# A change to a kernel

A Trainium2 kernel in raw Bass. Each change is traced through the code before it is run; then its result is given, and at the end why.

## The inputs

The reference program's inputs, by name, type and shape:

~~~text
x: float32 [1250, 1024]
src: int32 [40000]
dst: int32 [40000]
L0_gnn_rms_w: float32 [1024]
L0_gnn_W_down: float32 [1024, 256]
L0_gnn_Wl: float32 [256, 256]
L0_gnn_Wr: float32 [256, 256]
L0_gnn_att: float32 [4, 64]
L0_gnn_W_up: float32 [256, 1024]
L0_mix_Wq: float32 [1024, 1024]
L0_mix_bq: float32 [1024]
L0_mix_Wk: float32 [1024, 1024]
L0_mix_bk: float32 [1024]
L0_mix_Wv: float32 [1024, 1024]
L0_mix_bv: float32 [1024]
L0_mix_Wo: float32 [1024, 1024]
L0_mix_bo: float32 [1024]
L0_ffn_gate_w: float32 [512, 1024]
L0_ffn_up_w: float32 [512, 1024]
L0_ffn_down_w: float32 [1024, 512]
L0_ffn_s_in: float32 [1]
L0_ffn_s_in_down: float32 [1]
~~~

## The kernel

This version passes the check below. Parts that the changes do not touch are left out, as marked.

~~~python
import math
from contextlib import ExitStack
import concourse.bass as bass
from concourse import mybir
ALU = mybir.AluOpType
ACT = mybir.ActivationFunctionType
AX = mybir.AxisListType
F32 = mybir.dt.float32
BF16 = mybir.dt.bfloat16
I32 = mybir.dt.int32
U8 = mybir.dt.uint8
U16 = mybir.dt.uint16
P = 128
N = 1250
E = 40000
D = 1024
HID = 256
H = 4
DH = HID // H
MR = DH + 1
HR = DH + 2
SLOPE = 0.2
ROW = H * HR
I = 512
C = 10
EARLY = 6
NC = 128
NP = NC * C
LAST_ROWS = N - NC * (C - 1)
EP = 125
KB = D // P
R = 6
# ... lines 33 to 37 left out
DG_HI, DG_LO = 40, 32
TC = E // EP
# ... lines 40 to 46 left out
QB = 16
SCALE = (D // 16) ** -0.5
EXPONENT = 0x7F800000
CELL, MIDDLE = 0xFFE0, 0x0010
BINADE, HALF_BIT = 0x7F80, 0x0040
# ... lines 52 to 61 stand in the diff
    (3, 1, 4, (-2, 9), (0, 2)), (4, 0, 0, (-1, 0), (1, 2)), (3, 0, 5, (-1, 1), (0, 2)), (4, 1, 1, (-1, 1), (1, 0)),
    (7, 1, 4, (0, 0), (3, 0)), (6, 0, 1, (0, 1), (2, 0)), (7, 0, 6, (1, 0), (3, 0)), (5, 0, 0, (1, 0), (2, 2)),
    (8, 1, 1, (2, 0), (5, 0)), (8, 0, 0, (3, 0), (4, 1)), (9, 1, 0, (4, 0), (5, 1)), (9, 0, 0, (5, 0), (6, 1)),
# ... lines 65 to 67 left out
FROM_HIGH = [(h, m) for h in range(2) for m in (*HIGH, *LOW)]
FROM_LOW = [(0, m) for m in LOW] + [(1, m) for m in LOW] + [(0, m) for m in HIGH] + [(1, m) for m in HIGH]
ORDER = {"p": FROM_HIGH, "kv": FROM_LOW, "t1": FROM_LOW,
# ... lines 71 to 81 left out
ROUNDS = rounds()
LAST = len(ROUNDS) - 1
LAST_OF = [g for g, (_, _, _, _, last) in enumerate(ROUNDS) if last]
GATHERED = [sum(ROUNDS[i][2] for i in range(g % 4, g + 1, 4)) for g in range(LAST + 1)]
def product_groups():
# ... lines 87 to 93 stand in the diff
                g.append(("p0c", 0, "dve"))
            g.append((kind, i, eng))
    g += [("bias", 0, "dve"), ("bias", 1, "dve")] + [("base", i, "act") for i in range(2 * EARLY)]
    return g
def gps_layer(nc, x, src, dst, rms_w, w_down, wl, wr, att, w_up, wq, bq, wk_t, bk, wv_t, bv,
              wo_t, bo, gate_w, up_w, down_w, s_in, s_in_down, out):
    groups = product_groups()
    index_of = {(k, i): n for n, (k, i, _) in enumerate(groups)}
    taken = []
    count = {"act": 0, "dve": 0}
    for _, _, e in groups:
        count[e] += 1
        taken.append(count[e])
    with ExitStack() as ctx:
# ... lines 108 to 111 left out
        def sem(name):
            return ctx.enter_context(nc.semaphore(name))
        msg_table = nc.dram_tensor("msg_table", (NP, ROW), F32, kind="Internal").ap()
# ... lines 115 to 117 left out
        xr_table = nc.dram_tensor("xr_table", (NP, H * MR), F32, kind="Internal").ap()
# ... lines 119 to 124 left out
        bv_bc = big_b[:, KB * D:KB * D + D]
        bk_bc = big_b[:, KB * D + D:KB * D + 2 * D]
# ... lines 127 to 131 left out
        hid_t = big_a[:, 3072:3072 + 2 * NP].rearrange("p (k n) -> p k n", k=2)
        wslot = [sb(f"wslot{i}", [P, KB * HALF]) for i in range(2)]
        xr_sb = sb("xr_sb", [NC, C, H * MR])
# ... lines 135 to 139 left out
        xg_mem = round_mem[:, 0:4752]
        m_mem = round_mem[:, 4752:7872]
        acc_sb = sb("acc_sb", [NC, C, ROW])
# ... lines 143 to 147 left out
        far_col = sb("far_col", [NC, 1])
        att_sb = sb("att_sb", [P, H, DH])
        watt = sb("watt", [P, 4, H])
# ... lines 151 to 155 left out
        node_pi = sb("node_pi", [NC, C], I32)
# ... lines 157 to 160 left out
        rrms = sb("rrms", [NC, C])
# ... lines 162 to 175 left out
        tot = sb("tot", [DG_HI, 1])
        top_first = sb("top_first", [NC, C, H])
        colsum2 = sb("colsum2", [P, KB, 2])
        tick = sb("tick", [P, 2])
        blk_max_1 = sb("blk_max_1", [P, 256])
        flags = sb("flags", [P, 2])
        flags_all = sb("flags_all", [P, 2])
        flags_i = sb("flags_i", [P, 2], I32)
        acc = ps("acc", [P, 4, HALF])
        turned = ps("turned", [P, 4 * HALF])
        tp = turned[:, 0:2 * HALF].rearrange("p (a n) -> p a n", a=2)
        tpb = turned[:, 2 * HALF:].bitcast(BF16).rearrange("p (a n) -> p a n", a=2)
        receiver = turned[0:NC, 0:H * MR].rearrange("p (h d) -> p h d", d=MR)
        m4 = turned[0:NC, 4 * HALF - R * H * MR:].rearrange("p (j h d) -> p j h d", j=R, d=MR)
# ... lines 190 to 193 left out
        src_copied = sem("src_copied")
        csr_out, csr_in, key_in = sem("csr_out"), sem("csr_in"), sem("key_in")
# ... lines 196 to 201 stand in the diff
        table_out = sem("table_out")
        vb_in = sem("vb_in")
        bo_in = sem("bo_in")
# ... lines 205 to 211 left out
        pool_const = sem("pool_const")
# ... lines 213 to 217 left out
        wd_scaled, watt_done = sem("wd_scaled"), sem("watt_done")
        xt_tp, xt_taken = sem("xt_tp"), sem("xt_taken")
        digits_done, hist_read = sem("digits_done"), sem("hist_read")
        tot_done, off_done, csr_done = sem("tot_done"), sem("off_done"), sem("csr_done")
        flag_in, flag_all = sem("flag_in"), sem("flag_all")
        order_done, over_done = sem("order_done"), sem("over_done")
# ... lines 224 to 229 left out
        acc_full = sem("acc_full")
        acc_taken = {"act": sem("acc_taken_act"), "dve": sem("acc_taken_dve")}
# ... lines 232 to 250 left out
        base = xhat
# ... lines 252 to 271 left out
        gnn_out = [xr_sb[:, c, 0:HID] for c in range(C)]
        running = [acc_sb[:, c, 0:H * MR] for c in range(C)]
        gnn_nat = [acc_sb[:, c, 0:HID] for c in range(C)]
        y_scaled = [acc_sb[:, :, :].rearrange("p c f -> p (c f)")[:, i * D:(i + 1) * D] for i in range(2)]
        wgu_sb = wslot[1][:, :].bitcast(BF16).rearrange("p (k d) -> p k d", k=KB)
        wdn_sb = wslot[0][:, 0:4 * I].bitcast(BF16).rearrange("p (k d) -> p k d", k=4)
        wup_sb = wslot[0][:, 4 * I:4 * I + 2 * D].rearrange("p (k d) -> p k d", k=2)
# ... lines 279 to 285 stand in the diff
        row_junk = m_mem[:, 0:NP // 4].bitcast(BF16)
        dst_i = m_mem[0:EP, 320:320 + TC].bitcast(I32)
        digit = m_mem[0:EP, 640:640 + 2 * TC].bitcast(I32).rearrange("p (a t) -> p a t", a=2)
        digit_f = xg_mem[0:EP, 2 * R * ROW + D:2 * R * ROW + D + TC].bitcast(BF16).rearrange("p (a t) -> p a t", a=2)
        iota_i = m_mem[0:NC, 1280:1280 + 64].bitcast(I32)
        iota_f = m_mem[0:NC, 1344:1344 + 64]
        iota_pairs = m_mem[0:EP, 2688:2688 + DG_HI].bitcast(BF16).rearrange("p (a b) -> p a b", b=2)
        hist = m_mem[0:DG_HI, 1440:1472]
        hist_inc = m_mem[0:DG_HI, 1472:1504]
        hist_exc = m_mem[0:DG_HI, 1504:1536]
# ... lines 296 to 302 left out
        rank_f = m_mem[0:NC, 1940:1940 + C]
        rank_i = m_mem[0:NC, 1950:1950 + C].bitcast(I32)
# ... lines 305 to 317 left out
        before = m_mem[0:EP, 1600:1600 + EP]
# ... lines 319 to 324 left out
        near_i = over[:, 24:24 + R].bitcast(I32)
        near_f, mine, none_f = (over[:, 30 + 6 * i:30 + 6 * i + R] for i in range(3))
        idx_over = over[:, 50:50 + R].bitcast(I32)
        slot_f = over[:, 60:60 + R]
# ... lines 329 to 334 stand in the diff
                   for a, b in ((wslot[1][0:EP, 0:hot_hi], wslot[1][0:EP, hot_hi:hot_hi + hot_lo]),
                                (xr_sb[0:EP, :, :].rearrange("p c f -> p (c f)")[:, 0:hot_hi], big_a[0:EP, 5632:5632 + hot_lo]))]
# ... lines 337 to 355 left out
        def user_ahead(c, h):
            b, at = bank_of[c, h], x2_made.index((c, h))
# ... lines 358 to 372 left out
        def _(sp):
# ... lines 374 to 392 left out
            sp.dma_start(s_in_bc[:, 0:1], s_in.rearrange("(a b) -> a b", a=1).to_broadcast([P, 1])).then_inc(consts_in, 16)
            sp.dma_start(s_in_bc[:, 1:2], s_in_down.rearrange("(a b) -> a b", a=1).to_broadcast([P, 1])).then_inc(consts_in, 16)
# ... lines 395 to 397 left out
            def store(q):
                sp.wait_ge(wq_done, q + 1)
                to = gu_dram[q * 2 * P:(q + 1) * 2 * P, :] if q < 4 else dn_dram[(q - 4) * 4 * P:(q - 3) * 4 * P, :]
                j = 2 if q < 4 else 4
                sp.dma_start(to.rearrange("(j p) d -> p j d", p=P),
                             steps_of[q].rearrange("p (j d) -> p j d", j=j)).then_inc(wt_out[q // 2], 16)
            sp.wait_ge(key_done, 1)
            sp.dma_start(csr_dram[1].rearrange("(a b) -> a b", a=DG_HI), hist).then_inc(csr_out, 16)
            sp.dma_start(csr_dram[2].rearrange("(a b) -> a b", a=DG_HI), key).then_inc(csr_out, 16)
            sp.wait_ge(csr_out, 32)
            with nc.allow_non_contiguous_dma(reason="one value per node"):
# ... lines 409 to 427 stand in the diff
            for q in range(2, 4):
                store(q)
            sp.wait_ge(w_quantized, 2)
# ... lines 431 to 443 stand in the diff
                    sp.wait_ge(p0_summed, KB)
                sp.dma_start(view(n), uses[n][1]).then_inc(w_in[n % 2], 16)
                if n == 8:
                    sp.wait_ge(acc_taken["dve"], taken[index_of["kv", 15]])
                    sp.dma_start(bias_bc, bo.rearrange("(a d) -> a d", a=1).to_broadcast([P, D])).then_inc(bo_in, 16)
            sp.wait_ge(acc_full, read_by[10])
# ... lines 450 to 456 left out
            sp.wait_ge(acc_full, index_of["bias", 1] + 1)
            for c in range(C - 1):
                sp.dma_start(base[:, c, :], x[c * NC:(c + 1) * NC, :]).then_inc(x_in[c], 16)
            sp.wait_ge(mul_done, LAST + 1)
# ... lines 461 to 473 left out
        def _(pool):
            steps = [0]
            def step(ins):
                steps[0] += 1
                ins.then_inc(pool_step, 1)
                pool.wait_ge(pool_step, steps[0])
# ... lines 480 to 492 left out
            step(nc.gpsimd.affine_select(out=ident[:], in_=ident[:], compare_op=ALU.not_equal, fill=1.0,
                                         base=0, pattern=[[-1, P]], channel_multiplier=1))
# ... lines 495 to 503 left out
            nc.gpsimd.memset(xhat[:, C - 1, :], 0.0).then_inc(pool_const, 1)
            nc.gpsimd.memset(acc_sb[:], 1.0).then_inc(pool_const, 1)
            nc.gpsimd.iota(key_node_i, pattern=[[1, DG_LO]], base=0, channel_multiplier=DG_LO).then_inc(pool_const, 1)
            step(nc.gpsimd.memset(far_col[:], 0.0))
            nc.gpsimd.affine_select(out=far_col[:], in_=far_col[:], compare_op=ALU.is_gt, fill=FAR, base=LAST_ROWS,
                                    pattern=[[0, 1]], channel_multiplier=-1).then_inc(pool_const, 1)
            nc.gpsimd.memset(tick[:], 1.0).then_inc(over_tick, 1)
# ... lines 511 to 514 left out
            pool.wait_ge(pool_const, 10)
# ... lines 516 to 518 left out
            pool.wait_ge(stats_done, C + 1)
            nc.gpsimd.tensor_tensor(rrms[:], small[:], minus_half[:], ALU.pow).then_inc(rstd_done, 1)
            pool.wait_ge(flag_in, 1)
# ... lines 522 to 535 stand in the diff
                pool.wait_ge(sort_count, 1)
                nc.gpsimd.iota(is_node.bitcast(I32), pattern=[[1, N]], base=0, channel_multiplier=0).then_inc(sort_const, 1)
                nc.gpsimd.memset(before, 1.0).then_inc(sort_const, 1)
                pool.wait_ge(sort_const, 2)
                nc.gpsimd.affine_select(out=before, in_=before, compare_op=ALU.is_gt, fill=0.0, base=0,
# ... lines 541 to 543 left out
                pool.dma_start(is_node, csr_dram[0, 0:N].unsqueeze(0).to_broadcast([EP, N])).then_inc(sort_row, 16)
                pool.wait_ge(sort_place, 1)
                pool.wait_ge(sort_src, 16)
                with pool.Fori(0, TC) as t:
                    nc.gpsimd.tensor_copy(place_1i, place_i[:, bass.ds(t, 1)]).then_inc(sort_pick, 1)
                    nc.gpsimd.tensor_copy(src_1i, src_i[:, bass.ds(t, 1)]).then_inc(sort_pick, 1)
                    pool.wait_ge(sort_pick, 2 * t + 2)
# ... lines 551 to 567 stand in the diff
                pool.wait_ge(wq_done, 6)
                with pool.Fori(0, rounds_over) as r:
                    for c in range(C):
                        pool.wait_ge(over_tick, r * (2 * C) + (2 * c + 1))
                        pool.wait_ge(over_edge, r * C + (c + 1))
                        nc.gpsimd.tensor_tensor(tick[:, 1:2], tick[:, 1:2], tick[:, 1:2], ALU.mult).then_inc(over_tick, 1)
                        pool.indirect_dma_start(near_i, None, src_table, bass.IndirectOffsetOnAxis(edge_i, 1)).then_inc(over_near, 16)
                        pool.wait_ge(over_tick, r * (2 * C) + (2 * c + 2))
                        pool.wait_ge(over_idx, r * C + (c + 1))
                        nc.gpsimd.tensor_tensor(tick[:, 1:2], tick[:, 1:2], tick[:, 1:2], ALU.mult).then_inc(over_tick, 1)
                        for j in range(R):
                            pool.indirect_dma_start(xg_over[:, j, :], None, msg_table,
                                                    bass.IndirectOffsetOnAxis(idx_over[:, j:j + 1], 0)).then_inc(over_xg, 16)
# ... lines 581 to 585 left out
            def rescale(g):
                c, _, n, _, _ = ROUNDS[g]
# ... lines 588 to 622 left out
        def _(pe):
            done = [0]
            def group(kind, i, products, behind=None):
                n = index_of[kind, i]
                assert n == done[0]
                done[0] += 1
                if n >= 4:
                    pe.wait_ge(acc_taken[groups[n - 4][2]], taken[n - 4])
                for nth, (o, a, b, first, last) in enumerate(products):
                    if behind and nth == behind[0]:
                        pe.wait_ge(behind[1], behind[2])
                    if first is None:
                        mm = nc.tensor.transpose(o(acc[:, n % 4, :]), a, b)
                    else:
                        mm = nc.tensor.matmul(o(acc[:, n % 4, :]), a, b, start=first, stop=last)
                mm.then_inc(acc_full, 1)
            def count_receivers(q):
                pe.wait_ge(digits_done, q + 1)
                hi, lo = one_hot[q % 2]
                for t in range(TP):
                    mm = nc.tensor.matmul(hist_ps, hi[:, t // 2, :, t % 2], lo[:, t // 2, :, t % 2],
                                          start=(q == 0 and t == 0), stop=(q == PIECES - 1 and t == TP - 1))
                mm.then_inc(hist_read, 1)
            pe.wait_ge(pool_const, 1)
            def turn_rows(c):
                pe.wait_ge(xhat_done, c + 1)
                for h in range(2):
# ... lines 650 to 652 left out
                    for k in range(4):
                        kk = 4 * h + k
                        mm = nc.tensor.transpose(tp[:, h, k * NC:(k + 1) * NC], xhat[:, c, kk * P:(kk + 1) * P],
                                                 ident[0:NC, 0:NC])
                    mm.then_inc(xt_tp, 1)
            for c in range(3):
                turn_rows(c)
            for n in range(5):
# ... lines 661 to 663 left out
                for m in range(2):
                    group("hid", 2 * n + m, [(lambda a: a[:, 0:NH2], wd_sb[:, k, m * P:(m + 1) * P],
                                              xhat_t[:, k, n * NH2:(n + 1) * NH2], k == 0, k == KB - 1)
# ... lines 667 to 686 stand in the diff
                with pe.If(unordered > 0):
                    pe.wait_ge(sort_const, 3)
                    pe.wait_ge(sort_count, 2)
                    for i in range(2):
                        mm = nc.tensor.matmul(tp[0:EP, i, :], before, place_of[:, i * HALF:(i + 1) * HALF], start=True, stop=True)
                    mm.then_inc(sort_sum, 1)
                    pe.wait_ge(sort_part, 1)
                    nc.tensor.matmul(tp[0:EP, 0, 0:N - 2 * HALF], before, place_of[:, 2 * HALF:N], start=True, stop=True).then_inc(sort_sum, 1)
# ... lines 695 to 786 left out
            def gate_up(c):
# ... lines 788 to 792 left out
                for h in range(2):
                    for k in range(KB):
                        mm = nc.tensor.matmul(acc[0:NC, 2 + h, :], q_t[c % 2][:, k, 0:NC], wgu_sb[:, k, h * HALF:(h + 1) * HALF],
                                              start=(k == 0), stop=(k == KB - 1))
                mm.then_inc(gu_full, 1)
            def down(c):
# ... lines 799 to 803 left out
                for k in range(4):
                    mm = nc.tensor.transpose(tpb[:, 1, k * P:k * P + NC], h_bf[c % 2][:, k * P:(k + 1) * P], identb[0:NC, 0:NC])
# ... lines 806 to 813 left out
                for h in range(2):
                    for k in range(4):
                        mm = nc.tensor.matmul(tp[0:NC, h, :], h_t[c % 2][:, k, 0:NC], wdn_sb[:, k, h * HALF:(h + 1) * HALF],
                                              start=(k == 0), stop=(k == 3))
                mm.then_inc(down_full, 1)
# ... lines 819 to 822 left out
            for k in range(-1, C + 2):
# ... lines 824 to 829 left out
                if 0 <= k + 1 < C:
                    gate_up(k + 1)
# ... lines 832 to 845 stand in the diff
        @block.scalar
        def _(act):
            steps = [0]
            def step(ins):
                steps[0] += 1
                ins.then_inc(act_step, 1)
                act.wait_ge(act_step, steps[0])
            def normalize(c):
                act.wait_ge(rstd2_done, squared.index(c) + 1)
# ... lines 855 to 857 left out
                nc.scalar.activation(ln2[c % 2], base[:, c, :], ACT.Identity, scale=rstd[:, c:c + 1],
                                     bias=less_mean[:, c:c + 1]).then_inc(ln2_done, 1)
            def take_attention(c):
                act.wait_ge(gt_tp, c + 1)
                nc.scalar.copy(gnn_tr[:, :, c * NC:(c + 1) * NC],
                               tp[:, c % 2, 0:2 * NC].rearrange("p (k n) -> p k n", k=2)).then_inc(gt_taken, 1)
            def take(n):
                kind, i, _ = groups[n]
                act.wait_ge(acc_full, n + 1)
                a = acc[:, n % 4, :]
                t = acc_taken["act"]
                if kind == "hid":
                    nn, mm = divmod(i, 2)
                    nc.scalar.copy(hid_t[:, mm, nn * NH2:(nn + 1) * NH2], a[:, 0:NH2]).then_inc(t, 1)
                elif kind == "lr":
                    if i == 0:
                        act.wait_ge(rstd_done, C + 1)
                        act.wait_ge(pool_const, 10)
                    nc.scalar.activation(acc_sb[:, i, :].rearrange("p (h d) -> p h d", d=HR)[:, :, 1:MR],
                                         a[0:NC, 0:HID].rearrange("p (h d) -> p h d", d=DH), ACT.Copy, scale=rrms[:, i:i + 1])
# ... lines 878 to 891 stand in the diff
                elif kind == "t1":
                    h, m = ORDER["t1"][i]
                    nc.scalar.copy(mat_b[:, m, h * HALF:(h + 1) * HALF], a).then_inc(t, 1)
                elif kind == "base":
                    c, h = ORDER["base"][i]
                    act.wait_ge(acc_full, index_of["base", ORDER["base"].index((c, 1))] + 1)
                    nc.scalar.copy(base_at[c][:, 4 * h:4 * h + 4, :], a.rearrange("p (k n) -> p k n", k=4)).then_inc(t, 1)
                elif kind == "t2":
                    to, nb = ORDER["t2"][i]
                    nc.scalar.activation(mat_a[:, to, nb * HALF:(nb + 1) * HALF], a, ACT.Copy, scale=SCALE).then_inc(t, 1)
            def take_rows(c):
                for h in range(2):
                    act.wait_ge(xt_tp, 2 * c + h + 1)
                    nc.scalar.copy(xhat_t[:, 4 * h:4 * h + 4, c * NC:(c + 1) * NC],
                                   tp[:, h, 0:4 * NC].rearrange("p (k n) -> p k n", k=4)).then_inc(xt_taken, 1)
# ... lines 907 to 910 left out
            for k in range(KB):
                nc.scalar.activation(wd_sb[:, k, :], wd_sb[:, k, :], ACT.Copy, scale=rms_col[:, k:k + 1]).then_inc(wd_scaled, 1)
            take_rows(2)
            for n in range(5):
                for m in range(2):
                    take(index_of["hid", 2 * n + m])
# ... lines 917 to 934 stand in the diff
                    for h in range(2):
                        ins = nc.scalar.activation(row_junk, xhat_t[:, i - 3, h * (NP // 2):(h + 1) * (NP // 2)], ACT.Identity,
                                                   accum_out=colsum2[:, i - 3, h:h + 1])
                        ins.then_inc(colsum2_done, 1)
                        act.wait_ge(colsum2_done, 2 * (i - 3) + h + 1)
            act.wait_ge(order_done, 2)
            rounds_over = act.value_load(flags_i[0:1, 1:2], min_val=0, max_val=E)
            with act.If(rounds_over > 0):
                with act.Fori(0, rounds_over) as r:
                    for c in range(C):
                        act.wait_ge(over_z, r * C + (c + 1))
                        nc.scalar.activation(pz[:, 0], z[:, 0], ACT.Exp, scale=-1.0).then_inc(over_e, 1)
                act.wait_ge(over_done, 1)
            for g, (c, _, slots, first, _) in enumerate(ROUNDS):
# ... lines 949 to 951 left out
                for h in range(H):
                    ins = nc.scalar.activation(pz[:, g % 2, 0:slots + 1, h], z[:, g % 3, 0:slots + 1, h], ACT.Exp, scale=-1.0,
                                               bias=z[:, (g + 1) % 3, top_slot(g + 1), h:h + 1])
                ins.then_inc(e_done, 1)
                act.wait_ge(e_done, g + 1)
                for h in range(H):
# ... lines 958 to 961 left out
                    for j in range(slots):
                        ins = nc.scalar.activation(to[:, :, j], xg[g % 4][:, j, h * HR + 1:(h + 1) * HR], ACT.Copy, scale=pz[:, g % 2, j, h:h + 1])
# ... lines 964 to 1027 left out
        def _(dve):
            steps = [0]
            def step(ins):
                steps[0] += 1
                ins.then_inc(dve_step, 1)
                dve.wait_ge(dve_step, steps[0])
# ... lines 1034 to 1099 left out
            nc.vector.tensor_scalar(flags[0:EP, 0:1], flags[0:EP, 0:1], 0.0, None, ALU.is_lt).then_inc(flag_in, 1)
# ... lines 1101 to 1104 left out
            def one_hots(q):
                if q >= 2:
                    dve.wait_ge(hist_read, q - 1)
                for i, w in enumerate((DG_HI, DG_LO)):
                    ins = nc.vector.tensor_tensor(one_hot[q % 2][i],
                                                  digit_f[:, i, q * TP:(q + 1) * TP].rearrange("p (t b) -> p t b", b=2)
                                                  .unsqueeze(2).to_broadcast([EP, TP // 2, w, 2]),
                                                  iota_pairs[:, 0:w, :].unsqueeze(1).to_broadcast([EP, TP // 2, w, 2]), ALU.is_equal)
                ins.then_inc(digits_done, 1)
            for q in range(2):
                one_hots(q)
            def weight_max(n):
# ... lines 1117 to 1130 stand in the diff
                step(scales(blk_max[n][:, :], gs[:, n:n + 1], (sc8, inv), (e, magic)))
            def piece(q):
                n, i = divmod(q, 2)
                if q >= 1:
                    dve.wait_ge(wq_done, q)
                inv, sc8 = (f[:, i * 128:(i + 1) * 128] for f in w_factors[n][0:2])
                quantized(wslot[n % 2][:, i * 2 * D:(i + 1) * 2 * D], steps_of[q], (sc8, inv), cells, steps_of[q],
                          D if n < 2 else I).then_inc(wq_done, 1)
# ... lines 1139 to 1146 left out
            step(nc.vector.tensor_tensor(wt.rearrange("p (a h d) -> p a h d", a=4, h=H),
                                         wlr_sb.rearrange("p k (a h d) -> p (k a) h d", a=2, h=H),
                                         att4.unsqueeze(1).to_broadcast([P, 4, H, DH]), ALU.mult))
# ... lines 1150 to 1175 stand in the diff
            step(nc.vector.tensor_reduce(flags[0:NC, 1:2], rank_f, AX.X, ALU.max))
# ... lines 1177 to 1195 stand in the diff
                dve.wait_ge(sort_const, 3)
                nc.vector.tensor_copy(node_row, is_node.bitcast(I32)).then_inc(sort_dve, 1)
# ... lines 1198 to 1200 left out
                with dve.Fori(0, TC) as t:
                    nc.vector.tensor_scalar(is_node, node_row, dst_col[:, bass.ds(t, 1)], None, ALU.is_equal).then_inc(sort_dve, 1)
# ... lines 1203 to 1214 left out
                with dve.Fori(0, TC) as t:
                    begun = 2 * TC + 3
# ... lines 1217 to 1228 left out
            def take(n):
                kind, i, _ = groups[n]
                dve.wait_ge(acc_full, n + 1)
                a = acc[:, n % 4, :]
                t = acc_taken["dve"]
                if kind in ORDER:
                    h, m = ORDER[kind][i]
                    cols = slice(h * HALF, (h + 1) * HALF)
                if kind == "p0c":
                    step(nc.vector.tensor_scalar(p0_sb[:], a[:, 0:KB], -2.0, None, ALU.mult))
                    nc.vector.scalar_tensor_tensor(p0_sb[:], bv_col[:], float(N), p0_sb[:], ALU.mult, ALU.add).then_inc(t, 1)
                elif kind == "p":
                    dve.wait_ge(vb_in, 32)
                    nc.vector.scalar_tensor_tensor(mat_b[:, m, cols], bv_bc[:, cols], colsum[:, m:m + 1], a,
                                                   ALU.mult, ALU.add).then_inc(t, 1)
                elif kind == "kv":
                    nc.vector.scalar_tensor_tensor(mat_a[:, m, cols], bk_bc[:, cols], p0_sb[:, m:m + 1], a,
                                                   ALU.mult, ALU.add).then_inc(t, 1)
                elif kind == "bias":
                    dve.wait_ge(bo_in, 16)
# ... lines 1249 to 1254 stand in the diff
            slot_b = iota_f[:, 0:SLOTS].unsqueeze(1).to_broadcast([NC, C, SLOTS])
            step(nc.vector.tensor_tensor(t_idx, neigh, node_b, ALU.subtract))
# ... lines 1257 to 1262 left out
            piece(4)
            piece(5)
            weight_end(2)
            dve.wait_ge(colsum2_done, 2 * KB)
            step(nc.vector.tensor_tensor(colsum[:], colsum2[:, :, 0], colsum2[:, :, 1], ALU.add))
            dve.nop().then_inc(colsum_done, 1)
# ... lines 1269 to 1274 stand in the diff
                                               receiver.unsqueeze(1).to_broadcast([NC, n, H, MR]), ALU.add)
            def close(g):
                c, _, n, _, last = ROUNDS[g]
# ... lines 1278 to 1281 left out
                if last:
# ... lines 1283 to 1287 left out
                    nc.vector.tensor_tensor(gnn_out[c].rearrange("p (h d) -> p h d", d=DH), heads[:, :, 0:DH],
                                            den.unsqueeze(2).to_broadcast([NC, H, DH]), ALU.mult).then_inc(gnn_norm, 1)
            rounds_over = dve.value_load(flags_i[0:1, 1:2], min_val=0, max_val=E)
            with dve.If(rounds_over > 0):
                seq = [0]
                def link(ins, r):
                    seq[0] += 1
                    ins.then_inc(over_dve, 1)
                    dve.wait_ge(over_dve, seq[0] if r is None else r * LINKS + (3 + seq[0]))
                LINKS = 16 * C
                dve.wait_ge(xr_in, 16 * C)
                nc.vector.tensor_tensor(next_edge, start_f, cap_f[:], ALU.add).then_inc(over_dve, 1)
                nc.vector.tensor_tensor(left, deg_f, cap_f[:], ALU.subtract).then_inc(over_dve, 1)
                nc.vector.tensor_copy(slot_f, iota_f[:, 0:R]).then_inc(over_dve, 1)
                dve.wait_ge(over_dve, 3)
                with dve.Fori(0, rounds_over) as r:
                    for c in range(C):
# ... lines 1305 to 1312 left out
                        dve.wait_ge(over_xg, r * (16 * R * C) + 16 * R * (c + 1))
# ... lines 1314 to 1377 left out
            def sum_p0(n):
# ... lines 1379 to 1383 left out
                if k == 0:
                    dve.wait_ge(w_in[1 - h], 32 if h == 0 else 48)
                    ins = nc.vector.tensor_scalar(p0_part[h], w, colsum[:, 0:1], None, ALU.mult)
                else:
                    dve.wait_ge(p0_summed, n)
                    ins = nc.vector.scalar_tensor_tensor(p0_part[h], w, colsum[:, k:k + 1], p0_part[h], ALU.mult, ALU.add)
                ins.then_inc(p0_summed, 1)
            def add_bias(c):
                n = rows(c)
                dve.wait_ge(x_in[c], 32)
                ins = nc.vector.tensor_tensor(base[0:n, c, :], x_last if c == C - 1 else base[:, c, :], bias_bc[0:n, :], ALU.add)
                ins.then_inc(bias_added, 1)
            def add_base(c):
                dve.wait_ge(acc_taken["act"], taken[index_of["base", ORDER["base"].index((c, 1))]])
# ... lines 1398 to 1400 left out
            def sum_bias(k):
                if k == 0:
                    dve.wait_ge(acc_taken["act"], taken[index_of["t1", 15]])
                    dve.wait_ge(acc_taken["dve"], taken[index_of["p", 15]])
                    ins = nc.vector.tensor_scalar(bias_part, mat_b[:, 0, :], bq_col[:, 0:1], None, ALU.mult)
                else:
# ... lines 1407 to 1413 stand in the diff
                    take(n)
                zz, top = z[:, g % 3], z[:, (g + 1) % 3, top_slot(g + 1), :]
                if g >= 2:
                    dve.wait_ge(e_done, g - 1)
                step(nc.vector.scalar_tensor_tensor(m4[:, 0:slots, :, 1:MR], m4[:, 0:slots, :, 1:MR], 0.0,
                                                    att_sb[0:NC].unsqueeze(1).to_broadcast([NC, slots, H, DH]), ALU.max, ALU.mult))
# ... lines 1420 to 1424 left out
                nc.vector.tensor_reduce(top, zz[:, 0:slots + 1].rearrange("p j h -> p h j"), AX.X, ALU.min).then_inc(z_done, 1)
# ... lines 1426 to 1485 left out
~~~

## The check

Each version is built for the chip and then run in the instruction-level simulator with its race detector on. The run must end, and the outputs must be finite and agree with the reference within bounds. A version can fail by a data race, a semaphore race, a deadlock, NaN or inf, wrong values, a read of memory that it has not written, or a refusal by the build. The simulator fills memory that was never written with NaN and refuses most reads of bytes that still belong to an earlier tile.

## Change 1, to the kernel above

~~~diff
--- before.py
+++ after.py
@@ -52,10 +52,10 @@
 TIE_UP = 1.0 + 2.0 ** -22
 HALF = 512
 NH2 = NP // 5
-PRODUCTS_AT, GROUP_STEP = 173.0, {"p0c": 2.0, "bias": 1.0}
-ROUND_0_AT, ROUND_STEP = 168.0, 8.5
+PRODUCTS_AT, GROUP_STEP = 172, {"p0c": 2.0, "bias": 1.0}
+ROUND_0_AT, SLOT_STEP, ROUND_OVER, TAKE_STEP = 160, 0.95, 2.2, 0.7
 P0_TURNED_AT = 14
-BIAS_SUMS_AT, X_AT = 40, 55
+BIAS_SUMS_AT, X_AT = 40, 59
 X2_PLAN = (
     (0, 0, 6, (-2, 1), (-2, 0)), (0, 1, 2, (-2, 1), (-1, 0)), (1, 1, 0, (-2, 3), (-1, 0)), (1, 0, 3, (-2, 5), (-1, 0)),
     (5, 1, 2, (-2, 7), (0, 0)), (2, 1, 0, (-2, 7), (-1, 2)), (6, 1, 6, (-2, 7), (0, 2)), (2, 0, 5, (-2, 9), (-1, 2)),
@@ -87,7 +87,7 @@
     g = []
     for n in range(5):
         g += [("hid", 2 * n, "act"), ("hid", 2 * n + 1, "act")]
-    g += [("lr", c, "act") for c in range(C)] + [("lin", 0, "act")]
+    g += [("lr", c, "act") for c in range(C)]
     for kind, eng in (("gram", "act"), ("p", "dve"), ("kv", "dve"), ("t1", "act"), ("t2", "act")):
         for i in range(16):
             if kind == "p" and i == P0_TURNED_AT:
@@ -196,6 +196,7 @@
         key_done = sem("key_done")
         ranked, rank_done = sem("ranked"), sem("rank_done")
         perm_out, perm_in = sem("perm_out"), sem("perm_in")
+        lin_full, lin_taken = sem("lin_full"), sem("lin_taken")
         xr_out, xr_in = sem("xr_out"), sem("xr_in")
         gnn_out_sem, gnn_in = sem("gnn_out"), [sem("gnn_in0"), sem("gnn_in1")]
         w_in = [sem("w_in0"), sem("w_in1")]
@@ -279,7 +280,7 @@
         wt = xg_mem[:, 2 * R * ROW:2 * R * ROW + D]
         cells = wt.bitcast(BF16)
         steps_of = [wslot[q // 2 % 2][:, q % 2 * 2 * D:q % 2 * 2 * D + D].bitcast(BF16) for q in range(6)]
-        blk_max = [xg_mem[:, 2 * R * ROW - 256:2 * R * ROW], blk_max_1, acc_sb[:, C - 1, 0:256]]
+        blk_max = [xg_mem[:, 2 * R * ROW - 256:2 * R * ROW], blk_max_1, blk_max_1]
         factors_01 = xg_mem[:, 1600:1600 + 4 * 256].rearrange("p (a b) -> p a b", a=4)
         w_factors = [(a[:, 0, 0:256], a[:, 1, 0:128].bitcast(BF16), a[:, 2, 0:256], a[:, 3, 0:256])
                      for a in (factors_01, factors_01, acc_sb)]
@@ -329,6 +330,8 @@
         neigh = m_mem[0:NC, 640:640 + C * SLOTS].bitcast(I32).rearrange("p (c j) -> p c j", c=C)
         tri = xg_mem[0:DG_HI, 4600:4600 + DG_HI]
         hist_ps = tpb[0:DG_HI, 1, 0:2 * DG_LO].bitcast(F32)
+        off_ps = tpb[0:DG_HI, 1, 2 * DG_LO:2 * DG_LO + 2].bitcast(F32)
+        lin_ps = tpb[0:NC, 0, 0:4 * H * C].bitcast(F32).rearrange("p (c h) -> p c h", c=C)
         hot_hi, hot_lo = TP * DG_HI // 2, TP * DG_LO // 2
         one_hot = [(a.bitcast(BF16).rearrange("p (t a b) -> p t a b", a=DG_HI, b=2),
                     b.bitcast(BF16).rearrange("p (t a b) -> p t a b", a=DG_LO, b=2))
@@ -409,19 +412,19 @@
                 sp.dma_start(key_row, csr_dram[2].unsqueeze(0).to_broadcast([NC, NP])).then_inc(key_in, 16)
                 sp.dma_start(key_col, csr_dram[2].rearrange("(c p) -> p c", p=NC)).then_inc(key_in, 16)
                 sp.dma_start(unplaced[:, :, 2], csr_dram[1].rearrange("(c p) -> p c", p=NC)).then_inc(csr_in, 16)
-            store(0)
             sp.wait_ge(csr_done, 1)
             sp.dma_start(csr_dram[0].rearrange("(a b) -> a b", a=DG_HI), hist_exc).then_inc(csr_out, 16)
             sp.wait_ge(csr_out, 48)
             with nc.allow_non_contiguous_dma(reason="one value per node"):
                 sp.dma_start(unplaced[:, :, 1], csr_dram[0].rearrange("(c p) -> p c", p=NC)).then_inc(csr_in, 16)
-            sp.wait_ge(acc_taken["act"], taken[index_of["lin", 0]])
-            sp.dma_start(xr_table.rearrange("(c p) f -> p c f", p=NC), xr_sb[:]).then_inc(xr_out, 16)
-            sp.dma_start(msg_table.rearrange("(c p) f -> p c f", p=NC), acc_sb[:]).then_inc(table_out, 16)
+            store(0)
             store(1)
             sp.wait_ge(w_quantized, 1)
             sp.wait_ge(wt_out[0], 32)
             sp.dma_start(view(2), uses[2][1]).then_inc(w_in[0], 16)
+            sp.wait_ge(lin_taken, 1)
+            sp.dma_start(xr_table.rearrange("(c p) f -> p c f", p=NC), xr_sb[:]).then_inc(xr_out, 16)
+            sp.dma_start(msg_table.rearrange("(c p) f -> p c f", p=NC), acc_sb[:]).then_inc(table_out, 16)
             sp.wait_ge(perm_out, 16 * C)
             with nc.allow_non_contiguous_dma(reason="three values per place"):
                 sp.dma_start(placed[:], perm_dram.rearrange("(c p) t -> p c t", p=NC)).then_inc(perm_in, 16)
@@ -431,13 +434,13 @@
             sp.wait_ge(wt_out[1], 32)
             sp.dma_start(view(3), uses[3][1]).then_inc(w_in[1], 16)
             store(4)
-            sp.wait_ge(acc_full, index_of["gram", 15] + 1)
-            sp.dma_start(bv_bc, bv.rearrange("(a d) -> a d", a=1).to_broadcast([P, D])).then_inc(vb_in, 16)
-            sp.dma_start(bk_bc, bk.rearrange("(a d) -> a d", a=1).to_broadcast([P, D])).then_inc(vb_in, 16)
             store(5)
             sp.wait_ge(w_quantized, 3)
             sp.wait_ge(wt_out[2], 32)
             sp.dma_start(view(4), uses[4][1]).then_inc(w_in[0], 16)
+            sp.wait_ge(acc_full, index_of["gram", 15] + 1)
+            sp.dma_start(bv_bc, bv.rearrange("(a d) -> a d", a=1).to_broadcast([P, D])).then_inc(vb_in, 16)
+            sp.dma_start(bk_bc, bk.rearrange("(a d) -> a d", a=1).to_broadcast([P, D])).then_inc(vb_in, 16)
             for n in range(5, 11):
                 sp.wait_ge(acc_full, read_by[n - 2])
                 if n == 5:
@@ -522,14 +525,12 @@
             nc.gpsimd.partition_all_reduce(flags_all[:, 0:1], flags[:, 0:1], P, bass.bass_isa.ReduceOp.max).then_inc(flag_all, 1)
             for n in range(2):
                 largest_weight(n)
-            pool.wait_ge(rank_done, 1)
             pool.wait_ge(csr_in, 32)
             for c in range(C):
+                pool.wait_ge(rank_done, c + 1)
                 pool.indirect_dma_start(perm_dram, bass.IndirectOffsetOnAxis(rank_i[:, c:c + 1], 0),
                                         unplaced[:, c, :], None).then_inc(perm_out, 16)
-            pool.wait_ge(start_done, 1)
             pool.wait_ge(src_copied, 32)
-            nc.gpsimd.partition_all_reduce(flags_all[:, 1:2], flags[:, 1:2], P, bass.bass_isa.ReduceOp.max).then_inc(flag_all, 1)
             pool.wait_ge(order_done, 1)
             unordered = pool.value_load(flags_i[0:1, 0:1], min_val=0, max_val=1)
             with pool.If(unordered > 0):
@@ -551,17 +552,24 @@
                     nc.gpsimd.tensor_tensor(tick[:, 0:1], tick[:, 0:1], tick[:, 0:1], ALU.mult)
                     pool.indirect_dma_start(src_table, bass.IndirectOffsetOnAxis(place_1i, 1), src_1i, None).then_inc(sort_put, 16)
                     pool.wait_ge(sort_put, 16 * t + 16)
-            pool.wait_ge(xr_out, 16)
+            def receivers(c):
+                pool.indirect_dma_start(xr_sb[:, c, :], None, xr_table,
+                                        bass.IndirectOffsetOnAxis(node_pi[:, c:c + 1], 0)).then_inc(xr_in, 16)
+            pool.wait_ge(start_done, 1)
             for c in range(C):
                 pool.indirect_dma_start(neigh[:, c, :], None, src_table,
                                         bass.IndirectOffsetOnAxis(start_i[:, c:c + 1], 1)).then_inc(neigh_in, 16)
+            nc.gpsimd.partition_all_reduce(flags_all[:, 1:2], flags[:, 1:2], P, bass.bass_isa.ReduceOp.max).then_inc(flag_all, 1)
             largest_weight(2)
-            for c in range(C):
-                pool.indirect_dma_start(xr_sb[:, c, :], None, xr_table,
-                                        bass.IndirectOffsetOnAxis(node_pi[:, c:c + 1], 0)).then_inc(xr_in, 16)
+            pool.wait_ge(xr_out, 16)
+            receivers(0)
+            step(nc.gpsimd.tensor_tensor(tick[:, 0:1], tick[:, 0:1], tick[:, 0:1], ALU.mult))
             pool.wait_ge(idx_done, 1)
             pool.wait_ge(table_out, 16)
             gather(0)
+            for c in range(1, C):
+                receivers(c)
+            pool.wait_ge(order_done, 2)
             nc.gpsimd.tensor_tensor(tick[:, 0:1], tick[:, 0:1], tick[:, 0:1], ALU.mult)
             rounds_over = pool.value_load(flags_i[0:1, 1:2], min_val=0, max_val=E)
             with pool.If(rounds_over > 0):
@@ -667,20 +675,22 @@
                                              for k in range(KB)])
                     if 2 * n + 3 + m < C:
                         turn_rows(2 * n + 3 + m)
-                for q in {2: (0, 1), 3: (2, 3)}.get(n, ()):
-                    count_receivers(q)
+                    for q in {4: (0, 1), 5: (2, 3)}.get(2 * n + m, ()):
+                        count_receivers(q)
+                    if 2 * n + m == 6:
+                        pe.wait_ge(tot_done, 1)
+                        pe.wait_ge(pool_const, 10)
+                        nc.tensor.matmul(off_ps, tri, tot[:], start=True, stop=True).then_inc(off_done, 1)
             pe.wait_ge(xt_taken, 2 * C)
-            pe.wait_ge(tot_done, 1)
-            pe.wait_ge(pool_const, 10)
-            nc.tensor.matmul(tp[0:DG_HI, 1, 0:1], tri, tot[:], start=True, stop=True).then_inc(off_done, 1)
+            pe.wait_ge(watt_done, 1)
             for c in range(C):
                 pe.wait_ge(acc_taken["act"], taken[index_of["hid", 2 * (c // 2) + 1]])
                 group("lr", c, [(lambda a: a[0:NC, :], hid_t[:, k, c * NC:(c + 1) * NC], wlr_sb[:, k, :],
                                  k == 0, k == 1) for k in range(2)])
-            pe.wait_ge(watt_done, 1)
-            group("lin", 0, [(lambda a, c=c: a[0:NC, 2 * H * c:2 * H * (c + 1)], hid_t[:, k, c * NC:(c + 1) * NC],
-                              watt[:, 2 * k:2 * k + 2, :].rearrange("p a h -> p (a h)"), k == 0, k == 1)
-                             for c in range(C) for k in range(2)])
+                for k in range(2):
+                    mm = nc.tensor.matmul(lin_ps[:, c, :], hid_t[:, k, c * NC:(c + 1) * NC],
+                                          watt[:, 2 * k:2 * k + 2, :].rearrange("p a h -> p (a h)"), start=(k == 0), stop=(k == 1))
+            mm.then_inc(lin_full, 1)
             def sum_places():
                 pe.wait_ge(order_done, 1)
                 unordered = pe.value_load(flags_i[0:1, 0:1], min_val=0, max_val=1)
@@ -832,14 +842,26 @@
                 for i in made_at((k, 1)):
                     x2(*i)
         round_of, freed, at = {}, {}, PRODUCTS_AT
-        for n in range(index_of["p", 0], len(groups)):
+        begun, n = ROUND_0_AT, index_of["p", 0]
+        for g, (_, _, slots, _, _) in enumerate(ROUNDS):
+            while n < len(groups):
+                kind, i, engine = groups[n]
+                full = max(at, freed.get(n - 4, 0)) + GROUP_STEP.get(kind, 7.0)
+                if full > begun:
+                    break
+                round_of[n], at = g, full
+                if kind == "base" and ORDER["base"][i][1] == 1:
+                    round_of[index_of["base", ORDER["base"].index((ORDER["base"][i][0], 0))]] = g
+                begun += TAKE_STEP if engine == "dve" else 0.0
+                freed[n] = begun + 0.8
+                n += 1
+            begun += ROUND_OVER + SLOT_STEP * slots
+            begun += 1.45 if g < KB or BIAS_SUMS_AT <= g < BIAS_SUMS_AT + KB else 0.0
+        for n in range(n, len(groups)):
             kind, i, _ = groups[n]
-            at = max(at, freed.get(n - 4, 0))
-            at += GROUP_STEP.get(kind, 7.0)
-            round_of[n] = max(0, math.ceil((at - ROUND_0_AT) / ROUND_STEP))
+            round_of[n] = LAST + 1
             if kind == "base" and ORDER["base"][i][1] == 1:
-                round_of[index_of["base", ORDER["base"].index((ORDER["base"][i][0], 0))]] = round_of[n]
-            freed[n] = max(at, ROUND_0_AT + round_of[n] * ROUND_STEP) + 1.5
+                round_of[index_of["base", ORDER["base"].index((ORDER["base"][i][0], 0))]] = LAST + 1
         def due(engine, g):
             return [n for n in round_of if groups[n][2] == engine
                     and (round_of[n] == g if g is not None else round_of[n] > LAST)]
@@ -878,14 +900,6 @@
                     nc.scalar.activation(xr_sb[:, i, :].rearrange("p (h d) -> p h d", d=MR)[:, :, 1:MR],
                                          a[0:NC, HID:2 * HID].rearrange("p (h d) -> p h d", d=DH), ACT.Copy,
                                          scale=rrms[:, i:i + 1]).then_inc(t, 1)
-                elif kind == "lin":
-                    for c in range(C):
-                        b = 2 * H * c
-                        nc.scalar.activation(acc_sb[:, c, 0:ROW:HR], a[0:NC, b:b + H], ACT.Identity, scale=rrms[:, c:c + 1],
-                                             bias=far_col[:, 0:1] if c == C - 1 else 0.0)
-                        ins = nc.scalar.activation(xr_sb[:, c, 0:H * MR:MR], a[0:NC, b + H:b + 2 * H], ACT.Copy,
-                                                   scale=rrms[:, c:c + 1])
-                    ins.then_inc(t, 1)
                 elif kind == "gram":
                     m, h = GRAM[i]
                     nc.scalar.copy(mat_a[:, m, h * HALF:(h + 1) * HALF], a).then_inc(t, 1)
@@ -917,18 +931,24 @@
                     if 2 * n + 3 + m < C:
                         take_rows(2 * n + 3 + m)
             def rank(c):
-                if c == 0:
-                    act.wait_ge(key_in, 32)
                 nc.scalar.activation(is_above, key_row, ACT.Sign, scale=-1.0, bias=key_col[:, c:c + 1],
                                      accum_out=rank_f[:, c:c + 1]).then_inc(ranked, 1)
                 act.wait_ge(ranked, c + 1)
+                nc.scalar.activation(rank_i[:, c:c + 1], rank_f[:, c:c + 1], ACT.Copy, scale=-0.5,
+                                     bias=0.5 * (NP - 1)).then_inc(rank_done, 1)
+            act.wait_ge(key_in, 32)
+            for c in range(3):
+                rank(c)
             for c in range(C):
                 take(index_of["lr", c])
-                if c >= 4:
-                    rank(c - 4)
-            for c in range(6, C):
-                rank(c)
-            take(index_of["lin", 0])
+                if c + 3 < C:
+                    rank(c + 3)
+            act.wait_ge(lin_full, 1)
+            for c in range(C):
+                nc.scalar.activation(acc_sb[:, c, 0:ROW:HR], lin_ps[:, c, 0:H], ACT.Identity, scale=rrms[:, c:c + 1],
+                                     bias=far_col[:, 0:1] if c == C - 1 else 0.0)
+                ins = nc.scalar.activation(xr_sb[:, c, 0:H * MR:MR], lin_ps[:, c, H:2 * H], ACT.Copy, scale=rrms[:, c:c + 1])
+            ins.then_inc(lin_taken, 1)
             for i in range(16):
                 take(index_of["gram", i])
                 if 3 <= i < 11:
@@ -1117,14 +1137,14 @@
                 dve.wait_ge(w_in[n % 2], 16 * (n // 2 + 1))
                 if n >= 1:
                     dve.wait_ge(gmax_done, n)
-                if n == 2:
-                    dve.wait_ge(table_out, 16)
                 step(block_max(blk_max[n][:, :], wslot[n % 2][:, :]))
                 nc.vector.tensor_reduce(wmax[:], blk_max[n][:, :], AX.X, ALU.max).then_inc(wmax_done, 1)
             def weight_factors(n):
                 dve.wait_ge(gmax_done, n + 1)
                 if n >= 1:
                     dve.wait_ge(wq_done, 2 * n)
+                if n == 2:
+                    dve.wait_ge(table_out, 16)
                 step(nc.vector.reciprocal(cscale[:, n:n + 1], gmax[:, n:n + 1]))
                 step(nc.vector.tensor_scalar(gs[:, n:n + 1], cscale[:, n:n + 1], FP8_MAX * FP4_MAX, None, ALU.mult))
                 inv, sc8, e, magic = w_factors[n]
@@ -1150,26 +1170,26 @@
             step(nc.vector.tensor_reduce(watt[:], wt.rearrange("p (a h d) -> p a h d", a=4, h=H), AX.X, ALU.add))
             nc.vector.tensor_scalar(watt[:], watt[:], -SLOPE, None, ALU.mult).then_inc(watt_done, 1)
             step(nc.vector.tensor_scalar(att4, att4, SLOPE - 1.0, None, ALU.mult))
-            weight_max(0)
             one_hots(2)
             one_hots(3)
-            weight_factors(0)
+            weight_max(0)
             dve.wait_ge(hist_read, PIECES)
             step(nc.vector.tensor_copy(hist, hist_ps))
             step(nc.vector.tensor_tensor_scan(hist_inc, ones32, hist, 0.0, ALU.mult, ALU.add))
             nc.vector.tensor_copy(tot[:], hist_inc[:, DG_LO - 1:DG_LO]).then_inc(tot_done, 1)
             step(nc.vector.tensor_scalar(key, hist, DEG_MAX, KEY_STEP, ALU.min, ALU.mult))
             nc.vector.tensor_tensor(key, key, key_node, ALU.add).then_inc(key_done, 1)
-            piece(0)
+            weight_factors(0)
             step(nc.vector.tensor_tensor(hist_exc, hist_inc, hist, ALU.subtract))
             dve.wait_ge(off_done, 1)
-            nc.vector.tensor_scalar(hist_exc, hist_exc, tp[0:DG_HI, 1, 0:1], None, ALU.add).then_inc(csr_done, 1)
+            nc.vector.tensor_scalar(hist_exc, hist_exc, off_ps, None, ALU.add).then_inc(csr_done, 1)
             weight_max(1)
+            dve.wait_ge(flag_all, 1)
+            nc.vector.tensor_copy(flags_i[:, 0:1], flags_all[:, 0:1]).then_inc(order_done, 1)
+            piece(0)
             piece(1)
             weight_end(0)
             weight_factors(1)
-            dve.wait_ge(ranked, C)
-            nc.vector.tensor_scalar(rank_i, rank_f, -0.5, 0.5 * (NP - 1), ALU.mult, ALU.add).then_inc(rank_done, 1)
             piece(2)
             dve.wait_ge(perm_in, 16)
             step(nc.vector.tensor_tensor(rank_f, deg_f, cap_f[:], ALU.subtract))
@@ -1177,19 +1197,10 @@
             nc.vector.tensor_copy(node_pi[:], node_f)
             step(nc.vector.tensor_copy(start_i[:], start_f))
             dve.nop().then_inc(start_done, 1)
-            dve.wait_ge(flag_all, 1)
-            nc.vector.tensor_copy(flags_i[:, 0:1], flags_all[:, 0:1]).then_inc(order_done, 1)
-            dve.wait_ge(flag_all, 2)
-            over_f = flags_all[:, 1:2]
-            step(nc.vector.tensor_scalar(over_f, over_f, 1.0, 1.0 / R, ALU.add, ALU.mult))
-            step(nc.vector.tensor_scalar(over_f, over_f, 0.5 - 0.5 / R, 0.0, ALU.add, ALU.max))
-            step(nc.vector.tensor_scalar(over_f, over_f, 1.5 * 2.0 ** 23, None, ALU.add))
-            step(nc.vector.tensor_scalar(over_f, over_f, -1.5 * 2.0 ** 23, None, ALU.add))
-            nc.vector.tensor_copy(flags_i[:, 1:2], over_f).then_inc(order_done, 1)
             weight_max(2)
             piece(3)
             weight_end(1)
-            dve.wait_ge(order_done, 2)
+            dve.wait_ge(order_done, 1)
             unordered = dve.value_load(flags_i[0:1, 0:1], min_val=0, max_val=1)
             with dve.If(unordered > 0):
                 dve.nop().then_inc(sort_count, 1)
@@ -1249,6 +1260,13 @@
                     cols = slice(i * HALF, (i + 1) * HALF)
                     nc.vector.scalar_tensor_tensor(bias_bc[:, cols], a, -2.0 * SCALE, bias_bc[:, cols],
                                                    ALU.mult, ALU.add).then_inc(t, 1)
+            dve.wait_ge(flag_all, 2)
+            over_f = flags_all[:, 1:2]
+            step(nc.vector.tensor_scalar(over_f, over_f, 1.0, 1.0 / R, ALU.add, ALU.mult))
+            step(nc.vector.tensor_scalar(over_f, over_f, 0.5 - 0.5 / R, 0.0, ALU.add, ALU.max))
+            step(nc.vector.tensor_scalar(over_f, over_f, 1.5 * 2.0 ** 23, None, ALU.add))
+            step(nc.vector.tensor_scalar(over_f, over_f, -1.5 * 2.0 ** 23, None, ALU.add))
+            nc.vector.tensor_copy(flags_i[:, 1:2], over_f).then_inc(order_done, 1)
             dve.wait_ge(neigh_in, 16 * C)
             node_b = node_f.unsqueeze(2).to_broadcast([NC, C, SLOTS])
             deg_b = deg_f.unsqueeze(2).to_broadcast([NC, C, SLOTS])
@@ -1269,6 +1287,7 @@
             def add_receiver(g):
                 c, _, n, first, _ = ROUNDS[g]
                 if first:
+                    dve.wait_ge(xr_in, 16 * C if c else 16)
                     step(nc.vector.tensor_copy(receiver, xr_sb[:, c, :].rearrange("p (h d) -> p h d", d=MR)))
                 dve.wait_ge(xg_in[g % 4], 16 * GATHERED[g])
                 return nc.vector.tensor_tensor(m4[:, 0:n], xg[g % 4][:, 0:n, :].rearrange("p j (h d) -> p j h d", d=HR)[:, :, :, 0:MR],
@@ -1407,7 +1426,6 @@
                     dve.wait_ge(bias_summed, k)
                     ins = nc.vector.scalar_tensor_tensor(bias_part, mat_b[:, k, :], bq_col[:, k:k + 1], bias_part, ALU.mult, ALU.add)
                 ins.then_inc(bias_summed, 1)
-            dve.wait_ge(xr_in, 16 * C)
             step(add_receiver(0))
             for g, (c, _, slots, first, _) in enumerate(ROUNDS):
                 for n in due("dve", g):
~~~

### Trace

1. The diff, in order.
- Constants: the round estimate gets `SLOT_STEP`, `ROUND_OVER`, `TAKE_STEP`; `X_AT` goes from 55 to 59.
- `product_groups` loses `lin`; new semaphores `lin_full`, `lin_taken`.
- `blk_max[2]` becomes `blk_max_1`; `off_ps` and `lin_ps` are new PSUM views.
- SP: `store(0)` goes after `csr_done`; the table stores go behind `lin_taken` and `view(2)`; the `bv`/`bk` loads go after `view(4)`.
- Pool: `rank_done` is waited per column; `flag_all` 2 comes after the neighbour gathers; the receiver gathers split into column 0, `gather(0)`, then columns 1 to 9; a wait on `order_done` 2 is added.
- PE: counts and offset matmul go inside the `hid` loop; `lin` matmuls are interleaved with `lr`.
- The round assignment is recomputed.
- ACT: three ranks run before `lr`; `rank_i` is made on ACT; `lin` is read from `lin_ps`.
- DVE: weight work is reordered, the `over_f` block moves later, and `add_receiver` waits on `xr_in`.

2. PSUM views. `tpb` is `turned[:, 1024:2048]` as BF16, so `tpb[:, 0]` is the third bank of `turned` and `tpb[:, 1]` the fourth. `hist_ps` takes fp32 columns 0 to 31 of the fourth, `off_ps` column 32. `lin_ps` takes 160 BF16 = 80 fp32 = 10 x 8 of the third. Shapes agree.

3. Can the offset matmul harm the histogram? Its `start=True` clears written-bits over its bank, but per the Trainium skill's PSUM page it clears bits, not data. The last count has `stop` at q = 3, issued at 2n+m = 5; the offset matmul is at 6. It waits `tot_done`, which follows `step(nc.vector.tensor_copy(hist, hist_ps))`. No engine still reads the bank. Closed by `pe.wait_ge(tot_done, 1)`.

4. `lin_ps` accumulation: for each c, k = 0 starts and k = 1 stops before c+1 starts, so no open group is cleared. `hid_t` for c is covered by the wait on `hid` group 2*(c//2)+1, since NH2 = 256 holds two columns c. `watt_done` is awaited before the loop. ACT reads after `lin_full`, and the later DVE writes to `m4` follow `lin_taken` through `xr_out` and `xr_in`. Closed.

5. Does PE stall the histogram? DVE runs `one_hots(2)` and `one_hots(3)` needing `hist_read` 1 and 2, which come at step 4 of the `hid` loop. Then `tot_done` needs `hist_read` 4, given at step 5, and PE waits for it at step 6. No cycle.

6. Ranks. `rank_i` is an ACT Copy with scale -0.5 and bias 639.5. For distinct keys the sign sum has odd parity over 1279 others, so the result is an exact integer from 0 to 1279. `act.wait_ge(ranked, c + 1)` precedes the read of `rank_f`. Pool waits `rank_done` c+1 before each scatter; these increments come from one ordered engine. DVE reuses `rank_f` only after `perm_in`, which needs all ten `perm_out`. Where `is_above` lies is left out.

7. `blk_max_1` reuse: `weight_max(1)` writes it, `weight_factors(1)` reads it through `scales(blk_max[n]...)`, then `piece(2)`, then `weight_max(2)` overwrites it. `piece` takes `w_factors[n][0:2]`, not `blk_max`. The `table_out` wait moves to `weight_factors(2)`, where `acc_sb` is first written as factors. Closed.

8. SP against DVE: `store(0)`, `store(1)` need pieces 0 and 1, which DVE makes after `csr_done`. `view(2)` then loads for `weight_max(2)`. `lin_taken` needs ACT, which needs `key_in` and the `lr` groups, none waiting on later SP work. `perm_in` follows, and DVE's wait for it comes after `piece(2)`. No cycle.

9. Flags: `order_done` 1 needs `flag_all` 1, issued by Pool before `largest_weight(0)`. `flag_all` 2 follows `start_done`, and DVE waits it after the sort branch. Pool waits `order_done` 2 after `gather(0)` and before loading `flags_i[0:1, 1:2]`. Each party reaches its increment. Closed.

10. Round assignment. `round_of` never decreases with n, and the base partner is moved to the later round as before. The question is whether `t1` 15 is taken in time for `sum_bias(0)` near round 40. Its full time is at least 172 + 48*7 + 2 = 510. With six slots a round costs 2.2 + 5.7 = 7.9; 40 rounds give 316, plus 11.6 for the first eight and 33*0.7 = 23.1, so `begun` is about 511. Fewer slots would push it to a later round, and a DVE wait ahead of ACT's take could hang. The old formula gave ceil((511-168)/8.5) = 41 as well, so round 41 alone does not settle it. `rounds()` and the position of `sum_bias` are left out; this stays open.

11. Receivers. Pool runs `receivers(0)`, then a `step` on `tick`, then waits `idx_done` and `table_out`, does `gather(0)`, and runs `receivers(c)` for c = 1 to 9. All ten have `.then_inc(xr_in, 16)`. The DVE reader is `dve.wait_ge(xr_in, 16 * C if c else 16)`, then a copy of `xr_sb[:, c, :]`.

12. Does anything order the completion of `receivers(0)` before the issue of `receivers(1)`? The `step` waits `pool_step`, raised by the `tick` tensor_tensor, which neither reads `xr_sb` nor waits `xr_in`. `idx_done` comes from DVE index work on `neigh`; its visible inputs are `neigh_in` and `flag_all`. `table_out` is an SP store. `gather(0)` has its own semaphores in `xg_in`; its body is not printed. No printed wait on `xr_in` stands on Pool.

13. So at the wait for 16, up to ten DMAs of 16 may be in flight on one semaphore. The Trainium skill's DMA page says DMAs on the same queue are not completion-ordered, and that two in flight sharing one semaphore let the earlier wait be met by the later one's increments; it asks for one semaphore per in-flight slot. For example 15 from column 0 and 1 from column 1 make 16 while part of `xr_sb[:, 0, :]` has not landed. Before the change the wait was 16*C = 160, satisfied only by all ten.

14. Is it the same shape as other partial waits? `x_in[c]` has one semaphore per column, `wt_out[q // 2]` is waited at its full 32, `perm_out` and `neigh_in` at 160. `csr_out` is waited at 32 before the third store is issued, so 48 is unambiguous. The wait at 16 on `xr_in` differs: later increments are issued without its first being awaited. For c > 0 the wait is 160 and exact.

15. Weighing. PSUM, ranks, flags and slot reuse close. The round estimate is a possible hang that unseen lines decide. The clear fault in printed code is `xr_in` at 16, which different DMA increments can meet; the stale read of `xr_sb[:, 0, :]` behind it would be a consequence. The race detector should report the semaphore first, unless it treats the Pool queue's DMAs as ordered. The forecast is a semaphore race.

Verdict before the run: it fails with a semaphore race (chance of passing: 36 in 100).

### Result

The version failed with a semaphore race.

~~~text
SemaphoreRace: DVE (I-8024) waits for semaphore $127 xr_in >= 16, which can be met by Pool (I-384) (incremented it to 16) and also by Pool (I-433) (incremented it to 160): on hardware the wait may pass after either.
~~~

## Trying a fix

Steps 11 to 13 found this fault: DVE's `xr_in` >= 16 can be met by I-384, likely column 0, or by I-433, which reaches 160. The repair must order columns 1 to 9 after column 0's completion; a Pool wait keeps every count and `gather(0)` early.

~~~diff
--- before.py
+++ after.py
@@ -568,4 +568,5 @@
             pool.wait_ge(table_out, 16)
             gather(0)
+            pool.wait_ge(xr_in, 16)
             for c in range(1, C):
                 receivers(c)
~~~

When Pool passes the new wait, only `receivers(0)` has been issued on `xr_in`, so its 16 is unambiguous. Every later increment is ordered after the increments that DVE's wait for 16 counts, and 160 still means all ten. No cycle is added, because `receivers(0)` needs only `xr_out`, already awaited. What remains is a second fault behind the first: the round assignment left open in step 10, or memory shared in left-out lines with the earlier ranks. Chance of passing: 76 in 100.

The patched version passed the check.

The pass confirms that the Pool wait closes the ambiguity and that the doubts named in the forecast do not fail the check; the patched version was not run on a chip. It cures the fault. It gives up the overlap of column 0's gather with the issue of columns 1 to 9. The forecast's "needs only `xr_out`" is inexact: `receivers(0)` also reads `node_pi`, covered by the earlier wait on `start_done`. Its "must" is too strict as well: a semaphore of its own for column 0 would also have removed the ambiguity.

## Why change 1 failed

An increment that a wait for at least a count did not count is safe when it is ordered after that wait, or after the increments that the wait counted; the later gathers had neither order. The removed `dve.wait_ge(xr_in, 16 * C)` protected the kernel before, since all ten were needed to meet it.

A run on a chip could go wrong: the DMA page of the Trainium skill says that two in-flight DMAs sharing a semaphore can fill an earlier count before that data has landed. `xr_sb[:, 0, :]` could then be copied partly stale.

The trace in hindsight. The trace's forecast was right, and for the right cause. Steps 11 to 13 decided it. Step 1 is wrong in one detail: the counts already stood in the loop over `hid` groups, and the change only moves them earlier in it. In step 10 the words "as well" do not follow: by its own six-slot numbers `begun` is 510.7 after 40 rounds, which is past 510, so `t1` 15 would fall in round 40, where the old formula gave 41.

Step 10 left a possible hang open because `rounds()` and the place of `sum_bias` are not printed; the patched version keeps the new round estimate and ends its run, which settles that doubt for the simulator. Step 6 left the place of `is_above` open, and the pass shows no fault there under the check. Step 12 worked without the bodies of `gather` and the index code; the message bears out its finding. The reservation in step 15, that the detector might treat the Pool queue's DMAs as ordered, did not come true.

To carry over. When a full-count wait on a shared DMA semaphore is lowered so that a consumer can start after the first transfer, check whether later transfers on that semaphore can be issued before the first has completed. If they can, give the first transfer its own semaphore, make the issuing engine wait for the first transfer's full count before it issues the next, or order the next issue after the consumer's wait.
